# A change to a kernel

A Trainium2 kernel in raw Bass. Each change is traced through the code before it is run; then its result is given, and at the end why.

## The inputs

The reference program's inputs, by name, type and shape:

~~~text
x: float32 [6250, 128]
src: int32 [206250]
dst: int32 [206250]
edge_attr_16: float32 [206250, 16]
edge_attr_16_n2: float32 [206250, 16]
L0_gnn_weight: float32 [128, 128]
L0_gnn_bias: float32 [128]
L1_gnn_Wq: float32 [128, 64]
L1_gnn_Wang_k: float32 [128, 16]
L1_gnn_Wlin_k: float32 [128, 64]
L1_gnn_W1k: float32 [16, 64]
L1_gnn_b1k: float32 [64]
L1_gnn_W2k: float32 [64, 64]
L1_gnn_Wang_v: float32 [128, 16]
L1_gnn_Wlin_v: float32 [128, 128]
L1_gnn_W1v: float32 [16, 64]
L1_gnn_b1v: float32 [64]
L1_gnn_W2v: float32 [64, 128]
L1_gnn_Wdot: float32 [8, 8]
L1_gnn_Wout: float32 [128, 128]
~~~

## The kernel

This version passes the check below. Parts that the changes do not touch are left out, as marked.

~~~python
from contextlib import ExitStack
import numpy as np
import concourse.bass as bass
from concourse import mybir
F32 = mybir.dt.float32
BF16 = mybir.dt.bfloat16
F16 = mybir.dt.float16
I32 = mybir.dt.int32
F8 = mybir.dt.float8e4
FR = mybir.dt.float32r
U8 = mybir.dt.uint8
U16 = mybir.dt.uint16
# ... lines 13 to 15 left out
P = 128
D = 128
DQ = 64
H = 8
EA = 16
HID = 64
GT = 4
GE = GT * P
# ... lines 24 to 27 left out
ROW = D + 2 * H
EXACT = 63
SLOTS = 64
HI = 32
WT = 8
WE = WT * P
PER = 16
MARK = 2.0 ** -11
# ... lines 36 to 41 stand in the diff
    with eng.If(held == value):
        body()
def semaphores(nc, ctx):
    held = {}
    def sem(name):
        if name not in held:
            held[name] = ctx.enter_context(nc.semaphore(name))
        return held[name]
    return sem
def clear_spent(eng, spent):
    nums = sorted(spent)
# ... lines 53 to 68 left out
def program(nc, a, out):
    N = a["n_nodes"]
    NB = a["x"].shape[0] // P
    NP = NB * P
    TILES = a["src_cols"].shape[1]
    G = TILES // GT
    TRASH = NP * NB
    halves = [(0, NB // 2), (NB // 2, NB)]
    T_bytes = nc.dram_tensor("adjacency_bytes", [NP, P * SPAN], U8, kind="Internal").ap()
    T_full = nc.dram_tensor("adjacency_full", [(TRASH + WE) * P, 1], F32, kind="Internal").ap()
    parts = {kind: nc.dram_tensor(f"parts_{kind}", [2 * EA, G * GE], F32, kind="Internal").ap()
# ... lines 80 to 87 left out
    same_row = nc.dram_tensor("same_row", [1, G * GE], F32, kind="Internal").ap()
# ... lines 89 to 94 left out
    with ExitStack() as whole:
        def keep(name, shape, dt=F32):
            return whole.enter_context(nc.sbuf_tensor(name, shape, dt))
        ident = keep("ident", [P, P])
        dinv = keep("dinv", [P, NB])
        first_edge = keep("first_edge", [P, NB], I32)
        last_edge = keep("last_edge", [P, NB], I32)
        has_edges = keep("has_edges", [P, NB])
# ... lines 103 to 105 left out
        row_next = keep("row_next", [P, NB], I32)
        dinv_s = keep("dinv_s", [P, NB])
        src_s = keep("src_s", [P, TILES], I32)
# ... lines 109 to 117 stand in the diff
                     row_first, row_next, neg_table, keep_table, NB, G)
        with nc.sbuf_tensor("feats_hops", [P, NB, D], F32) as feats:
            propagate(nc, sem, a, T_bytes, crowded, 0, parts, q_first, ident, dinv_s, x_res, feats, by_block, NB, G)
            propagate_full(nc, sem, a, as_matrix(T_full), crowded, 1, in_order["feats"], ident, dinv, x_res, feats, by_block, NB, halves)
            first_layer(nc, a, sem, spent, NB, ident, x_res, feats, dinv_s, x1_table, q_first, q_place, q_table, G)
# ... lines 123 to 129 stand in the diff
            return ctx.enter_context(nc.sbuf_tensor("c_" + name, shape, dt))
# ... lines 131 to 148 stand in the diff
            nc.tensor.matmul(over[:, 0:1], ones[:], most[:], start=True, stop=True).then_inc(joined, 1)
# ... lines 150 to 163 stand in the diff
    M = -(-NB // 2)
    BATCH = 32
    NBATCH = P // BATCH
# ... lines 167 to 169 left out
    of_pair = [[b for b in (2 * m, 2 * m + 1) if b < NB] for m in range(M)]
    def gathered(m):
        return 16 * sum(len(of_pair[u]) for u in range(m % 2, m + 1, 2))
    stores = [[2 * len(of_pair[m]), 2 * len(of_pair[m])] for m in range(M)]
# ... lines 174 to 176 left out
    with ExitStack() as ctx:
        def sb(name, shape, kind=F32):
            return ctx.enter_context(nc.sbuf_tensor("lists_" + name, shape, kind))
# ... lines 180 to 200 stand in the diff
        count = sb("count", [P, NB])
        rows = [sb(f"rows{s}", [P, 2, GE], I32) for s in range(2)]
        runs = [sb(f"runs{s}", [P, 2, SLOTS, 2], I32) for s in range(2)]
        valid = [sb(f"valid{s}", [P, 2, SLOTS]) for s in range(2)]
        code = [sb(f"code{s}", [P, 2, SLOTS]) for s in range(2)]
        ci = [sb(f"ci{s}", [P, P], I32) for s in range(2)]
        odd_lo = [sb(f"odd_lo{s}", [P, P], I32) for s in range(2)]
        shift_lo = [sb(f"shift_lo{s}", [P, P], I32) for s in range(2)]
# ... lines 209 to 215 stand in the diff
        deg = sb("deg", [P, NB])
        root = sb("root", [P, NB])
        aside = sb("aside", [P, NB])
# ... lines 219 to 222 left out
        turn_ps = [ctx.enter_context(nc.psum_tensor(f"lists_turn_ps{s}", [P, 512], F32)) for s in range(2)]
        table_ps = [ctx.enter_context(nc.psum_tensor(f"lists_table_ps{s}", [P, 4, P], I32)) for s in range(2)]
        word_lo = [table_ps[s][:, 0, :] for s in range(2)]
# ... lines 226 to 232 stand in the diff
        pads_clear = sem("pads_clear")
        same_set = sem("same_set")
        same_out = sem("same_out")
        dve_prep = sem("dve_prep")
        signed = sem("counted")
        row_ready = sem("row_ready")
        rows_got = [sem("landed"), sem("landed1")]
        start_ready = sem("ready")
        runs_got = [sem("runs_got0"), sem("runs_got1")]
        coded = sem("operand_set")
        turned = sem("pe_for_dve")
        decoded = sem("psum_left_by_dve")
        hit = sem("masked")
        hot = sem("onehot")
        hot_used = sem("onehot_used")
        hot_by_pool = sem("hot_by_pool")
# ... lines 249 to 251 left out
        fin = sem("fin")
        rooted = sem("rooted")
        block = ctx.enter_context(nc.Block())
# ... lines 255 to 261 stand in the diff
                sp.dma_start(same_row.rearrange("o (p t) -> (o p) t", p=P), same_f[:]).then_inc(same_out, 16)
                for g in range(2 * M):
                    m, side = divmod(g, 2)
                    sp.wait_ge(evicted, (g + 1) * (STAGE // TILE))
                    for par, b in enumerate(of_pair[m]):
                        by_node = T.rearrange("(p b) s -> p b s", b=NB)[side * STAGE:(side + 1) * STAGE, b, :].rearrange(
                            "(i odd) (h l) -> odd h i l", odd=2, h=HI)
                        for odd in range(2):
                            q = (2 * odd + par) * HI
                            sp.dma_start(by_node[odd], staged[g % 3][q:q + HI, :, :]).then_inc(stored[g % 3], 16)
                for g in range(2 * M - 3, 2 * M):
                    sp.wait_ge(stored[g % 3], written(g))
                sp.wait_ge(same_out, 16)
            where(nc, sp, flag, value, body)
# ... lines 276 to 283 stand in the diff
                        act.wait_ge(signed, n_signed[0] - 1)
                    nc.scalar.activation(signs[n_signed[0] % 2][:, 0:n], src, ACT.Sign, bias=node_half[:, b:b + 1],
                                         scale=-1.0, accum_out=into[:, b:b + 1]).then_inc(signed, 1)
                    n_signed[0] += 1
                def count_rows(m):
                    for b in of_pair[m]:
                        sign(coarse[:], G, below_row, b)
                def count_inside(m, par):
                    sign(rows[m % 2][:, par, :], GE, below, of_pair[m][par])
                def evict(t):
                    g, at = divmod(t, STAGE // TILE)
                    n, last = divmod(t + 1, BATCH // TILE)
                    if last == 0:
                        act.wait_ge(hot_used, n)
                    else:
                        act.wait_ge(tiled, n * (BATCH // TILE - 1) + last)
# ... lines 300 to 307 stand in the diff
                                   rows_ps[t % 2][:, :, 0:4 * LO].rearrange("q s (r w) -> q s r w", w=LW)).then_inc(evicted, 1)
                for m in range(-5, M):
                    for part in range(4):
# ... lines 311 to 317 stand in the diff
                                act.wait_ge(rows_got[(m + 3) % 2], gathered(m + 3))
                            count_inside(m + 3, part - 1)
                act.wait_ge(fin, 1)
                nc.scalar.activation(root[:], deg[:], ACT.Sqrt).then_inc(rooted, 1)
            where(nc, act, flag, value, body)
# ... lines 323 to 366 stand in the diff
            where(nc, pool, flag, value, body)
        @block.vector
        def _(dve):
            def body():
                done = [0]
                def chain(ins):
                    done[0] += 1
                    ins.then_inc(dve_prep, 1)
                    dve.wait_ge(dve_prep, done[0])
                def find_row(m):
                    at = slice(2 * m, 2 * m + len(of_pair[m]))
                    dve.wait_ge(signed, signed_rows[m])
                    chain(nc.vector.tensor_scalar(row_raw[:, at], below_row[:, at], 0.5, G / 2 - 1.0, ALU.mult, ALU.add))
                    chain(nc.vector.tensor_scalar(row[:, at], row_raw[:, at], 0.0, None, ALU.max))
                    nc.vector.tensor_scalar(row_i[:, at], row_raw[:, at], 0.0, None, ALU.max).then_inc(row_ready, 1)
                def find_start(m):
                    at = slice(2 * m, 2 * m + len(of_pair[m]))
                    dve.wait_ge(signed, signed_inside[m])
# ... lines 385 to 388 left out
                def list_runs(m):
                    s = m % 2
                    dve.wait_ge(runs_got[s], gathered(m))
                    for par, b in enumerate(of_pair[m]):
                        ins = nc.vector.tensor_scalar(valid[s][:, par, :], runs[s][:, par, :, 1], node[:, b:b + 1], 0.0,
                                                      ALU.is_equal, ALU.add, accum_out=count[:, b:b + 1])
                        ins.then_inc(dve_prep, 1)
                        done[0] += 1
                    if len(of_pair[m]) == 1:
                        nc.vector.memset(valid[s][:, 1, :], 0.0).then_inc(dve_prep, 1)
                        done[0] += 1
                    dve.wait_ge(dve_prep, done[0])
# ... lines 401 to 405 left out
                    nc.vector.tensor_copy(code[s][:, 0:n, SLOTS - 1],
                                          self_code[:, 2 * m:2 * m + n]).then_inc(coded, 1)
                def decode(m):
                    s = m % 2
                    dve.wait_ge(turned, m + 1)
                    if m >= 2:
                        dve.wait_ge(hot, NBATCH * (m - 1))
                        dve.wait_ge(hot_by_pool, NBATCH * (m - 1))
# ... lines 414 to 416 left out
                    nc.vector.tensor_scalar(shift_lo[s][:], ci[s][:], 3, 3, ALU.bitwise_and, ALU.logical_shift_left)
                    nc.vector.tensor_scalar(word_hi[s], ci[s][:], 4, HW - 1, ALU.logical_shift_right, ALU.bitwise_and)
                    chain(nc.vector.tensor_scalar(shift_hi[s][:], ci[s][:], 12, 1, ALU.bitwise_and, ALU.logical_shift_left))
                    nc.vector.scalar_tensor_tensor(out=byte_lo[s], in0=odd_lo[s][:], scalar=BIT_SIXTEENTH, in1=shift_lo[s][:],
                                                   op0=ALU.bitwise_or, op1=ALU.logical_shift_left)
                    nc.vector.tensor_tensor(byte_hi[s][:], one_byte[:].to_broadcast([P, P]), shift_hi[s][:],
                                            ALU.logical_shift_left).then_inc(decoded, 1)
                def spread(v, d, n):
                    return v[:, d:d + BATCH].unsqueeze(2).to_broadcast([P, BATCH, n])
                def one_hots(m, j):
                    s, d, n = m % 2, j * BATCH, m * NBATCH + j
                    if j == 0:
                        dve.wait_ge(decoded, m + 1)
                    if n >= 2:
                        dve.wait_ge(hot, n - 1)
# ... lines 432 to 439 stand in the diff
                    nc.vector.tensor_tensor(hot_lo[n % 3][:], hit_lo[n % 2][:], spread(byte_lo[s], d, LW),
# ... lines 441 to 464 stand in the diff
                    for j in range(NBATCH):
                        if m >= 0:
# ... lines 467 to 474 stand in the diff
                nc.vector.tensor_copy(aside[:], aside_i[:]).then_inc(fin, 1)
                chain(nc.vector.tensor_scalar(has_edges[:], count[:], 1.0, None, ALU.is_ge))
                dve.wait_ge(fin, 1)
                chain(nc.vector.tensor_tensor(shift[:], start[:, 0:NB], aside[:], ALU.subtract))
                chain(nc.vector.tensor_tensor(shift[:], shift[:], has_edges[:], ALU.mult))
                chain(nc.vector.tensor_tensor(first_edge[:], shift[:], aside[:], ALU.add))
                chain(nc.vector.scalar_tensor_tensor(out=final[:], in0=start[:, 0:NB], scalar=-1.0, in1=count[:],
                                                     op0=ALU.add, op1=ALU.add))
                chain(nc.vector.tensor_scalar(last_edge[:], final[:], 0.0, None, ALU.max))
                dve.wait_ge(rooted, 1)
                chain(nc.vector.reciprocal(dinv[:], root[:]))
            where(nc, dve, flag, value, body)
# ... lines 487 to 493 stand in the diff
                    if m >= 2:
                        pe.wait_ge(decoded, m - 1)
                    nc.tensor.transpose(turn_ps[s][:, 0:P], code[s][:].rearrange("p two e -> p (two e)"),
                                        ident[:]).then_inc(turned, 1)
                def multiply(m, j):
                    n = m * NBATCH + j
                    pe.wait_ge(hot, n + 1)
                    pe.wait_ge(hot_by_pool, n + 1)
                    his = hot_hi[n % 3][:].rearrange("p i w -> p (i w)").bitcast(F8)
                    los = hot_lo[n % 3][:].rearrange("p i w -> p (i w)").bitcast(F8)
                    for i in range(BATCH):
# ... lines 505 to 523 left out
def build_adjacency(nc, sem, a, T_flat, dt, parts, flag, value, q_first, same_row, ident, dinv, first_edge, last_edge,
                    has_edges, NB, NP, G, TRASH):
    TILES = G * GT
# ... lines 527 to 532 left out
    T = T_flat[0:NP * NP, :].rearrange("(d s) o -> d (s o)", s=NP)
    tag = "half_" if dt == F16 else "full_"
    with ExitStack() as ctx:
        def sb(name, shape, kind=F32):
            return ctx.enter_context(nc.sbuf_tensor(tag + name, shape, kind))
# ... lines 538 to 556 left out
        ones = sb("ones", [P, P])
# ... lines 558 to 566 left out
        part = sb("part", [P, WT])
# ... lines 568 to 579 left out
        before = sb("before", [P, NB])
# ... lines 581 to 587 left out
        same_f = sb("same_f", [P, TILES])
        dst_p = sb("dst_p", [P, TILES], I32)
        old_p = sb("old_p", [P, TILES], I32)
# ... lines 591 to 595 left out
        cols_in = sem("cols_in")
        pool_const = sem("pool_const")
        pool_step = sem("pool_step")
        paused = sem("paused")
        dve_prep = sem("dve_prep")
        zeros_set = sem("zeros_set")
        cleared = sem("cleared")
        row_in = [sem("hbm_in0"), sem("hbm_in1")]
# ... lines 604 to 620 left out
        same_set = sem("same_set")
        same_out = sem("same_out")
        q_cleared = sem("q_cleared")
        block = ctx.enter_context(nc.Block())
        @block.sync
        def _(sp):
            def body():
                sp.dma_start(src_i[:], a["src_cols"]).then_inc(cols_in, 16)
                sp.dma_start(bit[:], a["bit"]).then_inc(cols_in, 16)
                sp.dma_start(per_bit[:], a["per_bit"]).then_inc(cols_in, 16)
                sp.dma_start(dst_i[:], a["dst_cols"]).then_inc(cols_in, 16)
                sp.dma_start(dst_p[:], a["dst"].rearrange("o (p t) -> (o p) t", p=P)).then_inc(cols_in, 16)
                sp.dma_start(old_p[:], a["dst_before"].rearrange("o (p t) -> (o p) t", p=P)).then_inc(cols_in, 16)
                sp.wait_ge(same_set, 1)
                sp.dma_start(same_row.rearrange("o (p t) -> (o p) t", p=P), same_f[:]).then_inc(same_out, 16)
# ... lines 636 to 638 left out
                def both_keys(edges, s):
                    sp.dma_start(keys[s][0:NBITS, :],
                                 a["src"][:, edges].to_broadcast([NBITS, WE])).then_inc(row_in[s], 16)
# ... lines 642 to 659 left out
        def _(act):
            def body():
# ... lines 662 to 674 left out
                def halve(s):
                    nc.scalar.activation(halfs[s][:], masked[:], ACT.Identity, scale=per_bit[:],
                                         bias=minus_half[:]).then_inc(halved, 1)
                act.wait_ge(masked_n, 1)
                halve(0)
                def stored(kind, row):
                    rows = parts[kind][row * EA:(row + 1) * EA, :]
                    return rows.rearrange("f e -> (f e)").rearrange("(p c) -> p c", p=P)
                STORES = [[(n, kind, part_n)] for part_n in range(2) for n, kind in enumerate(("sh", "ea"))]
                def count_side(k, s):
# ... lines 685 to 687 left out
                    for j in range(WT):
# ... lines 689 to 691 left out
                        nc.scalar.activation(unused[0][j % 2][:], equal[j % 2][0][:], ACT.Relu, scale=4.0,
                                             bias=level[:, j // 4:j // 4 + 1],
                                             accum_out=counts[s][0][:, j:j + 1]).then_inc(counted[0], 1)
# ... lines 695 to 716 left out
        def _(pool):
            def body():
# ... lines 719 to 731 left out
                for j in range(4):
                    nc.gpsimd.affine_select(out=order[:, j, :], in_=order[:, j, :], compare_op=ALU.is_ge,
                                            fill=1.0 + MARK, base=-P * j, pattern=[[1, GE]],
                                            channel_multiplier=-1).then_inc(pool_const, 1)
# ... lines 736 to 751 left out
        def _(dve):
            def body():
                n_small = [0]
                def chain(ins):
                    n_small[0] += 1
                    ins.then_inc(dve_prep, 1)
                    dve.wait_ge(dve_prep, n_small[0])
# ... lines 759 to 790 left out
                def count_own(k, s):
# ... lines 792 to 797 left out
                    for j in range(WT):
# ... lines 799 to 801 left out
                        nc.vector.scalar_tensor_tensor(
                            out=unused[1][j % 2][:], in0=equal[j % 2][1][:], scalar=(BITS - 1) / 4.0,
                            in1=order[:, j % 4, :], op0=ALU.is_gt, op1=ALU.mult,
                            accum_out=counts[s][1][:, j:j + 1]).then_inc(counted[1], 1)
# ... lines 806 to 887 left out
def propagate(nc, sem, a, T, flag, value, parts, q_first, ident, dinv, x_res, feats, by_block, NB, G):
# ... lines 889 to 909 left out
    with ExitStack() as ctx:
        def sb(name, shape, dt=F32):
            return ctx.enter_context(nc.sbuf_tensor(name, shape, dt))
# ... lines 913 to 940 left out
        scaled = sem("staged")
# ... lines 942 to 944 left out
        block = ctx.enter_context(nc.Block())
# ... lines 946 to 970 left out
        def _(sp):
            def body():
                sp.dma_start(x_res[:], by_block(a["x_s"])).then_inc(x_in, 16)
                sp.wait_ge(zeros_set, 1)
                for m in range(TOTAL):
# ... lines 976 to 990 left out
                    if n is not None:
                        sp.wait_ge(e_cast, n + 1)
                        sp.wait_ge(e_taken, n + 1)
                        for part in range(2):
                            for kind_n, kind in enumerate(("sh", "ea")):
                                rows = flat(parts[kind][part * EA:(part + 1) * EA, :])
# ... lines 997 to 1096 left out
        def _(pool):
            def body():
                nc.gpsimd.memset(zeros_q[:], 0.0).then_inc(zeros_set, 1)
            where(nc, pool, flag, value, body)
        @block.vector
        def _(dve):
            def body():
# ... lines 1104 to 1115 left out
                def spread(v, b, n):
                    return v[:, b:b + n].unsqueeze(2).to_broadcast([P, n, D])
# ... lines 1118 to 1192 left out
def propagate_full(nc, sem, a, T, flag, value, in_order, ident, dinv, x_res, feats, by_block, NB, halves):
# ... lines 1194 to 1202 left out
    with ExitStack() as ctx:
        def sb(name, shape, dt=F32):
            return ctx.enter_context(nc.sbuf_tensor("full_" + name, shape, dt))
# ... lines 1206 to 1222 left out
        looped = sem("staged")
# ... lines 1224 to 1227 left out
        block = ctx.enter_context(nc.Block())
# ... lines 1229 to 1233 left out
        def _(sp):
            def body():
                sp.dma_start(x_res[:], by_block(a["x"])).then_inc(x_in, 16)
                def hop(k):
                    for m in range(STEPS):
                        half, b = divmod(m, NB)
                        b0, b1 = halves[half]
                        if m >= RING or not first(k):
                            sp.wait_ge(t_used, k * STEPS + m - RING + 1)
                        sp.dma_start(ring[m % RING][:, 0:(b1 - b0) * P],
                                     T[b * P:(b + 1) * P, b0 * P:b1 * P]).then_inc(t_in[m % RING], 16)
                in_hops(sp, hop)
                sp.wait_ge(final, 3)
                sp.dma_start(in_order.rearrange("(p b) d -> p b d", b=NB), feats[:]).then_inc(kept, 16)
                sp.wait_ge(kept, 16)
                sp.dma_start(feats[:], by_block(in_order)).then_inc(kept, 16)
                sp.dma_start(x_res[:], by_block(a["x_s"])).then_inc(kept, 16)
                sp.wait_ge(kept, 48)
            where(nc, sp, flag, value, body)
# ... lines 1253 to 1290 left out
        def _(act):
            def body():
                def hop(k):
                    for half in range(2):
                        for c, (lo, n) in enumerate(chunks[half]):
                            if c % 2 == 0:
                                chunk_ready(act, k, half, c)
                                at = halves[half][0] * P + lo
                                nc.scalar.copy(HT[:, at:at + n], acc[c][:, 0:n]).then_inc(by_act, 1)
                in_hops(act, hop)
            where(nc, act, flag, value, body)
        @block.gpsimd
        def _(pool):
            def body():
                nc.gpsimd.memset(feats[:], 0.0).then_inc(cleared, 1)
                pool.wait_ge(cleared, 1)
                def hop(k):
                    for q, (b, n) in enumerate(quads):
                        pool.wait_ge(looped, k * NQ + q + 1)
                        nc.gpsimd.tensor_tensor(feats[:, b:b + n, :], feats[:, b:b + n, :], S1[q % 2][:, 0:n, :],
                                                ALU.add).then_inc(s1_added, 1)
                in_hops(pool, hop)
            where(nc, pool, flag, value, body)
        @block.vector
        def _(dve):
            def body():
# ... lines 1317 to 1321 left out
                def hop(k):
# ... lines 1323 to 1328 left out
                    for q, (b, n) in enumerate(quads):
# ... lines 1330 to 1338 left out
                        last = nc.vector.tensor_tensor(U[:, b:b + n, :], S1[q % 2][:, 0:n, :],
# ... lines 1340 to 1354 left out
def first_layer(nc, a, whole_sem, spent, NB, ident, x_res, feats, dinv, x1_table, q_out, q_place, q_table, G):
    Q = [(b, min(4, NB - b)) for b in range(0, NB, 4)]
    NQ = len(Q)
    with ExitStack() as ctx:
        def sb(name, shape, dt=F32):
            return ctx.enter_context(nc.sbuf_tensor(f"l0_{name}", shape, dt))
# ... lines 1361 to 1364 left out
        def sem(name):
            held = ctx.enter_context(nc.semaphore(f"l0_{name}"))
            spent.append(held.num)
            return held
# ... lines 1369 to 1403 left out
        block = ctx.enter_context(nc.Block())
# ... lines 1405 to 1431 left out
        def _(pool):
            nc.gpsimd.memset(wdot[:], 0.0).then_inc(wdot_clear, 1)
            nc.gpsimd.memset(eps[:], EPS).then_inc(const, 1)
            for q, (b0, n) in enumerate(Q):
                pool.wait_ge(q_kept, q + 1)
                for b in range(b0, b0 + n):
                    nc.gpsimd.indirect_dma_start(
                        q_out, bass.IndirectOffsetOnAxis(ap=q_place[:, b:b + 1], axis=0),
                        q_all[:, b, :], None).then_inc(q_scattered, 16)
            pool.wait_ge(mid_set, 3)
            pool.wait_ge(q_tabled, 16)
            nc.gpsimd.indirect_dma_start(
                mid_q[:], None, q_table,
                bass.IndirectOffsetOnAxis(ap=mid_ix[:, 0:1], axis=0)).then_inc(mid_got, 16)
# ... lines 1446 to 1523 left out
        def _(dve):
# ... lines 1525 to 1530 left out
            def measure(q):
# ... lines 1532 to 1536 left out
                for j in range(n):
                    last = nc.vector.scalar_tensor_tensor(
# ... lines 1539 to 1572 left out
def locate_edges(nc, a, spent, ident, dinv, first_edge, last_edge, has_edges, by_place, dinv_s, src_s, fpos, q_place, row_first,
# ... lines 1574 to 1577 left out
    with ExitStack() as ctx:
        def sb(name, shape, dt=F32):
            return ctx.enter_context(nc.sbuf_tensor(f"s_{name}", shape, dt))
# ... lines 1581 to 1585 left out
        iota = sb("iota", [P, P])
        same = sb("same", [P, B, P])
# ... lines 1588 to 1607 left out
        counted = ctx.enter_context(nc.semaphore("s_counted"))
# ... lines 1609 to 1615 left out
        spent.extend(held.num for held in (tiles_in, chain_in, counted, steps, small, kept, stored, scanned, turn_done, copied, src_in,
                                              place_set, ordered_done, src_set, *out_done, *back_in))
        block = ctx.enter_context(nc.Block())
        quads = [(b, min(4, B - b)) for b in range(0, B, 4)]
        @block.sync
        def _(sp):
            sp.dma_start(by_place["dinv"].rearrange("(p b) -> p b", b=NB), dinv[:]).then_inc(out_done[0], 16)
            sp.dma_start(src_raw[:], a["src_cols"]).then_inc(src_in, 16)
            sp.dma_start(tile_dst[:].rearrange("p b e -> p (b e)"), a["tile_dst"]).then_inc(tiles_in, 16)
            sp.dma_start(tile_old[:].rearrange("p b e -> p (b e)"), a["tile_old"]).then_inc(tiles_in, 16)
            sp.dma_start(chain_dst[:], a["chain_dst"]).then_inc(chain_in, 16)
            sp.dma_start(chain_old[:], a["chain_old"]).then_inc(chain_in, 16)
            sp.wait_ge(out_done[0], 16)
            sp.dma_start(ordered[0][:], by_place["dinv"].rearrange("(t i) -> t i", i=P)).then_inc(back_in[0], 16)
            sp.wait_ge(place_set, 1)
            sp.dma_start(by_place["q_place"].rearrange("(p b) -> p b", b=NB), q_place_f[:]).then_inc(out_done[1], 16)
            sp.wait_ge(out_done[1], 16)
            sp.dma_start(ordered[1][:], by_place["q_place"].rearrange("(t i) -> t i", i=P)).then_inc(back_in[1], 16)
            sp.wait_ge(kept, 2)
            for table, src in ((keep_table, keep), (neg_table, neg)):
                sp.dma_start(table.rearrange("r c -> (r c)").rearrange("(p f) -> p f", p=P), src[:]).then_inc(stored, 16)
            sp.wait_ge(stored, 32)
        @block.gpsimd
        def _(pool):
            nc.gpsimd.iota(iota_i[:], [[1, P]], base=0, channel_multiplier=0).then_inc(counted, 1)
        @block.tensor
        def _(pe):
            pe.wait_ge(back_in[0], 16)
            nc.tensor.transpose(order_ps[0][:, 0:NB], ordered[0][:], ident[0:NB, 0:NB]).then_inc(ordered_done, 1)
            pe.wait_ge(back_in[1], 16)
            nc.tensor.transpose(order_ps[1][:, 0:NB], ordered[1][:], ident[0:NB, 0:NB]).then_inc(ordered_done, 1)
            pe.wait_ge(scanned, 1)
            for n, (b0, size) in enumerate(quads):
                for j in range(size):
                    tr = nc.tensor.transpose(turned[n][:, j * P:(j + 1) * P], spot[:, b0 + j, :], ident[:])
                tr.then_inc(turn_done, 1)
        @block.scalar
        def _(act):
            for n, into in enumerate((dinv_s, q_place)):
                act.wait_ge(ordered_done, n + 1)
                nc.scalar.copy(into[:], order_ps[n][:, 0:NB]).then_inc(copied, 1)
            for n, (b0, size) in enumerate(quads):
                act.wait_ge(turn_done, n + 1)
                nc.scalar.copy(fpos[:, b0 * P:(b0 + size) * P], turned[n][:, 0:size * P]).then_inc(copied, 1)
            act.wait_ge(copied, len(quads) + 2)
# ... lines 1661 to 1663 left out
            def chain(ins):
                done[0] += 1
                ins.then_inc(small, 1)
                dve.wait_ge(small, done[0])
# ... lines 1668 to 1718 left out
def edge_attention(nc, a, whole_sem, spent, parts, x1_table, src_ix, q_first, same_row, neg_table, keep_table, sums_table, ident,
                   fpos, G):
    N = G // 2
    BATCH = 4
    before = list(spent)
# ... lines 1724 to 1728 left out
    K = 2 * GT
    with ExitStack() as ctx:
        def sb(name, shape, dt=F32):
            return ctx.enter_context(nc.sbuf_tensor(f"e_{name}", shape, dt))
        def pair(name, shape, dt=F32):
            return [sb(f"{name}{s}", shape, dt) for s in range(2)]
        def sem(name):
            held = ctx.enter_context(nc.semaphore(f"e_{name}"))
            spent.append(held.num)
            return held
# ... lines 1739 to 1750 left out
        ones = sb("ones", [P, 2 * H])
# ... lines 1752 to 1754 left out
        iota = sb("iota", [P, P])
# ... lines 1756 to 1759 left out
        same = pair("same", [P, GE])
# ... lines 1761 to 1808 left out
        block = ctx.enter_context(nc.Block())
# ... lines 1810 to 2232 left out
def last_layer(nc, a, whole_sem, spent, sums_table, next_table, x1_table, ident, row_first, row_next, has_edges, x_res, out,
# ... lines 2234 to 2239 left out
    TILES = G * GT
# ... lines 2241 to 2248 left out
        def sb(name, shape, dt=F32):
            return ctx.enter_context(nc.sbuf_tensor(f"o_{name}", shape, dt))
        def sem(name):
            return ctx.enter_context(nc.semaphore(f"o_{name}"))
        def pair(name, shape):
            return [sb(f"{name}{s}", shape) for s in range(2)]
        rows = sb("rows", [P, NB, ROW])
# ... lines 2256 to 2267 left out
        ones = sb("ones", [H, D])
        spread = sb("spread", [H, D])
# ... lines 2270 to 2272 left out
        scale = [fall[:, n, :, :] for n in range(2)]
# ... lines 2274 to 2298 left out
        block = ctx.enter_context(nc.Block())
# ... lines 2300 to 2491 left out
            def chain(ins):
                done[0] += 1
                ins.then_inc(chained, 1)
                dve.wait_ge(chained, done[0])
# ... lines 2496 to 2572 left out
    dst = np.concatenate([np.asarray(inputs["dst"], np.int32), fill])
    v = {k: np.asarray(x) for k, x in inputs.items()}
    half = padded // (2 * GE)
# ... lines 2576 to 2621 left out
~~~

## The check

Each version is built for the chip and then run in the instruction-level simulator with its race detector on. The run must end, and the outputs must be finite and agree with the reference within bounds. A version can fail by a data race, a semaphore race, a deadlock, NaN or inf, wrong values, a read of memory that it has not written, or a refusal by the build. The simulator fills memory that was never written with NaN and refuses most reads of bytes that still belong to an earlier tile.

## Change 1, to the kernel above

~~~diff
--- before.py
+++ after.py
@@ -36,6 +36,7 @@
 BIT_16 = 88
 BIT_SIXTEENTH = 24
 SPAN = 64
+EARLY_PAIRS = 2
 LOW = 4
 def where(nc, eng, flag, value, body):
     held = eng.value_load(flag[0:1, 0:1], min_val=0, max_val=1)
@@ -109,9 +110,19 @@
         fpos = keep("fpos", [P, a["tile_dst"].shape[1]])
         crowded = keep("crowded", [P, 1], I32)
         spent = []
-        find_crowded(nc, a, crowded, spent)
         sem = semaphores(nc, whole)
-        build_by_lists(nc, sem, a, T_bytes, crowded, 0, same_row, ident, dinv, first_edge, last_edge, has_edges, NB, NP, G)
+        with ExitStack() as lists:
+            def listed(name, shape, dt=F32):
+                return lists.enter_context(nc.sbuf_tensor("lists_" + name, shape, dt))
+            coarse = listed("coarse", [P, G], I32)
+            node = listed("node", [P, NB])
+            node_half = listed("node_half", [P, NB])
+            row_cells = 2 * -(-NB // 2)
+            rows_by = [listed("below_row", [P, row_cells]), listed("row_raw", [P, row_cells]), listed("row", [P, row_cells]),
+                       listed("row_i", [P, row_cells], I32)]
+            find_crowded(nc, a, crowded, spent, coarse, node, node_half, rows_by, NB, G)
+            build_by_lists(nc, sem, a, T_bytes, crowded, 0, same_row, ident, dinv, first_edge, last_edge, has_edges, coarse, node,
+                           node_half, rows_by, NB, NP, G)
         build_adjacency(nc, sem, a, T_full, F32, parts, crowded, 1, q_first, same_row, ident, dinv, first_edge,
                         last_edge, has_edges, NB, NP, G, TRASH)
         locate_edges(nc, a, spent, ident, dinv, first_edge, last_edge, has_edges, by_place, dinv_s, src_s, fpos, q_place,
@@ -123,7 +134,7 @@
         edge_attention(nc, a, sem, spent, parts, x1_table, src_s, q_first, same_row, neg_table, keep_table, sums_table, ident,
                        fpos, G)
         last_layer(nc, a, sem, spent, sums_table, next_table, x1_table, ident, row_first, row_next, has_edges, x_res, out, NB, N, G)
-def find_crowded(nc, a, crowded, spent):
+def find_crowded(nc, a, crowded, spent, coarse, node, node_half, rows_by, NB, G):
     TILES = a["dst"].shape[1] // P
     with ExitStack() as ctx:
         def sb(name, shape, dt=F32):
@@ -131,18 +142,39 @@
         dst = sb("dst", [P, TILES], I32)
         later = sb("later", [P, TILES], I32)
         same = sb("same", [P, TILES])
+        node_i = sb("node_i", [P, NB], I32)
+        signs = [sb(f"signs{n}", [P, G], BF16) for n in range(2)]
+        below_row, row_raw, row, row_i = rows_by
         most = sb("most", [P, 1])
         ones = sb("ones", [P, P])
         over = ctx.enter_context(nc.psum_tensor("c_over", [P, 512], F32))
         loaded = ctx.enter_context(nc.semaphore("c_loaded"))
         compared = ctx.enter_context(nc.semaphore("c_compared"))
         joined = ctx.enter_context(nc.semaphore("c_joined"))
-        spent.extend(held.num for held in (loaded, compared, joined))
+        coarse_in = ctx.enter_context(nc.semaphore("c_coarse_in"))
+        numbered = ctx.enter_context(nc.semaphore("c_numbered"))
+        signed = ctx.enter_context(nc.semaphore("c_signed"))
+        found = ctx.enter_context(nc.semaphore("c_found"))
+        spent.extend(held.num for held in (loaded, compared, joined, coarse_in, numbered, signed, found))
         block = ctx.enter_context(nc.Block())
         @block.sync
         def _(sp):
             sp.dma_start(dst[:], a["dst"].rearrange("o (p t) -> (o p) t", p=P)).then_inc(loaded, 16)
+            sp.dma_start(coarse[:], a["dst_coarse"].to_broadcast([P, G])).then_inc(coarse_in, 16)
             sp.dma_start(later[:], a["dst_later"].rearrange("o (p t) -> (o p) t", p=P)).then_inc(loaded, 16)
+        @block.gpsimd
+        def _(pool):
+            nc.gpsimd.iota(node_i[:], [[P, NB]], base=0, channel_multiplier=1).then_inc(numbered, 1)
+        @block.scalar
+        def _(act):
+            act.wait_ge(compared, 1)
+            nc.scalar.activation(signs[1][:, 0:1], ones[:, 0:1], ACT.Sign).then_inc(signed, 1)
+            act.wait_ge(coarse_in, 16)
+            act.wait_ge(numbered, 3)
+            for b in range(2 * EARLY_PAIRS):
+                act.wait_ge(signed, b)
+                nc.scalar.activation(signs[b % 2][:], coarse[:], ACT.Sign, bias=node_half[:, b:b + 1], scale=-1.0,
+                                     accum_out=below_row[:, b:b + 1]).then_inc(signed, 1)
         @block.tensor
         def _(pe):
             pe.wait_ge(compared, 3)
@@ -150,14 +182,26 @@
         @block.vector
         def _(dve):
             nc.vector.memset(ones[:], 1.0).then_inc(compared, 1)
+            dve.wait_ge(numbered, 1)
+            nc.vector.tensor_copy(node[:], node_i[:]).then_inc(numbered, 1)
+            dve.wait_ge(numbered, 2)
+            nc.vector.tensor_scalar(node_half[:], node[:], -0.5, None, ALU.add).then_inc(numbered, 1)
             dve.wait_ge(loaded, 32)
             nc.vector.tensor_tensor(same[:], dst[:], later[:], ALU.is_equal).then_inc(compared, 1)
             dve.wait_ge(compared, 2)
             nc.vector.tensor_reduce(most[:], same[:], AX.X, ALU.max).then_inc(compared, 1)
             dve.wait_ge(joined, 1)
             nc.vector.tensor_scalar(crowded[:], over[:, 0:1], 0.5, None, ALU.is_gt).then_inc(compared, 1)
+            at = slice(0, 2 * EARLY_PAIRS)
+            dve.wait_ge(signed, 1 + 2 * EARLY_PAIRS)
+            nc.vector.tensor_scalar(row_raw[:, at], below_row[:, at], 0.5, G / 2 - 1.0, ALU.mult, ALU.add).then_inc(found, 1)
+            dve.wait_ge(found, 1)
+            nc.vector.tensor_scalar(row[:, at], row_raw[:, at], 0.0, None, ALU.max).then_inc(found, 1)
+            nc.vector.tensor_scalar(row_i[:, at], row_raw[:, at], 0.0, None, ALU.max).then_inc(found, 1)
+            dve.wait_ge(found, 3)
             dve.wait_ge(compared, 4)
-def build_by_lists(nc, sem, a, T, flag, value, same_row, ident, dinv, first_edge, last_edge, has_edges, NB, NP, G):
+def build_by_lists(nc, sem, a, T, flag, value, same_row, ident, dinv, first_edge, last_edge, has_edges, coarse, node,
+                   node_half, rows_by, NB, NP, G):
     LW = -(-NB // 2)
     LO = LOW * LW
     HW = HI // 4
@@ -180,21 +224,14 @@
         dst_p = sb("dst_p", [P, G * GT], I32)
         old_p = sb("old_p", [P, G * GT], I32)
         same_f = sb("same_f", [P, G * GT])
-        coarse = sb("coarse", [P, G], I32)
         ones = sb("ones", [P, P])
-        node_i = sb("node_i", [P, NB], I32)
-        node = sb("node", [P, NB])
-        node_half = sb("node_half", [P, NB])
         self_code = sb("self_code", [P, NB])
         iota_lo = sb("iota_lo", [P, LW], I32)
-        iota_hi = sb("iota_hi", [P, 2 * HW], I32)
+        iota_hi = sb("iota_hi", [P, HW], I32)
         one_byte = sb("one_byte", [P, 1], I32)
         signs = [sb(f"signs{n}", [P, GE], BF16) for n in range(2)]
-        below_row = sb("below_row", [P, 2 * M])
+        below_row, row_raw, row, row_i = rows_by
         below = sb("below", [P, 2 * M])
-        row = sb("row", [P, 2 * M])
-        row_raw = sb("row_raw", [P, 2 * M])
-        row_i = sb("row_i", [P, 2 * M], I32)
         inside = sb("inside", [P, 2 * M])
         start = sb("start", [P, 2 * M])
         start_i = sb("start_i", [P, 2 * M], I32)
@@ -209,7 +246,7 @@
         shift_hi = [sb(f"shift_hi{s}", [P, P], I32) for s in range(2)]
         byte_hi = [sb(f"byte_hi{s}", [P, P], I32) for s in range(2)]
         hit_lo = [sb(f"hit_lo{s}", [P, BATCH, LW], I32) for s in range(2)]
-        hit_hi = [sb(f"hit_hi{s}", [P, BATCH, 2 * HW], I32) for s in range(2)]
+        hit_hi = [sb(f"hit_hi{s}", [P, BATCH, HW], I32) for s in range(2)]
         hot_lo = [sb(f"hot_lo{s}", [P, BATCH, LW], I32) for s in range(3)]
         hot_hi = [sb(f"hot_hi{s}", [P, BATCH, 4 * HW], I32) for s in range(3)]
         staged = [sb(f"staged{s}", [P, STAGE // 2, LOW * SPAN], U8) for s in range(3)]
@@ -226,7 +263,6 @@
         byte_lo = [table_ps[s][:, 1, :] for s in range(2)]
         word_hi = [table_ps[s][:, 2, :] for s in range(2)]
         cols_in = sem("cols_in")
-        coarse_in = sem("hbm_in0")
         pool_step = sem("pool_step")
         pool_const = sem("pool_const")
         hot_clear = sem("cleared")
@@ -255,7 +291,6 @@
         @block.sync
         def _(sp):
             def body():
-                sp.dma_start(coarse[:], a["dst_coarse"].to_broadcast([P, G])).then_inc(coarse_in, 16)
                 sp.dma_start(dst_p[:], a["dst"].rearrange("o (p t) -> (o p) t", p=P)).then_inc(cols_in, 16)
                 sp.dma_start(old_p[:], a["dst_before"].rearrange("o (p t) -> (o p) t", p=P)).then_inc(cols_in, 16)
                 sp.wait_ge(same_set, 1)
@@ -276,8 +311,6 @@
         @block.scalar
         def _(act):
             def body():
-                act.wait_ge(coarse_in, 16)
-                act.wait_ge(dve_prep, 3)
                 n_signed = [0]
                 def sign(src, n, into, b):
                     if n_signed[0] >= 2:
@@ -300,8 +333,8 @@
                     if at == 0 and g >= 3:
                         act.wait_ge(stored[g % 3], written(g - 3))
                     half = TILE // 2
-                    if t == 0:
-                        act.wait_ge(pads_clear, 3)
+                    if at == 0 and g < 3:
+                        act.wait_ge(pads_clear, g + 1)
                     spans = staged[g % 3][:, at * half:(at + 1) * half, :].rearrange("q n c -> q (n c)").bitcast(U16)
                     spans = spans.rearrange("q (s r w) -> q s r w", s=2, w=SPAN // 2)
                     nc.scalar.copy(spans[:, :, :, 0:LW],
@@ -311,7 +344,7 @@
                         if m >= 0:
                             for i in range(P // TILE // 4):
                                 evict((m * 4 + part) * (P // TILE // 4) + i)
-                        if part == 0 and m + 5 < M:
+                        if part == 0 and EARLY_PAIRS <= m + 5 < M:
                             count_rows(m + 5)
                         if part in (1, 2) and 0 <= m + 3 < M and part - 1 < len(of_pair[m + 3]):
                             if part == 1:
@@ -323,44 +356,54 @@
         @block.gpsimd
         def _(pool):
             def body():
-                nc.gpsimd.iota(node_i[:], [[P, NB]], base=0, channel_multiplier=1).then_inc(pool_const, 1)
+                def fetch_rows(m):
+                    if m >= EARLY_PAIRS:
+                        pool.wait_ge(row_ready, m + 1 - EARLY_PAIRS)
+                    for par, b in enumerate(of_pair[m]):
+                        nc.gpsimd.indirect_dma_start(
+                            rows[m % 2][:, par, :], None, a["dst"].rearrange("o (g e) -> (o g) e", e=GE),
+                            bass.IndirectOffsetOnAxis(ap=row_i[:, b:b + 1], axis=0)).then_inc(rows_got[m % 2], 16)
+                def fetch_runs(m):
+                    pool.wait_ge(start_ready, m + 1)
+                    if m >= 2:
+                        pool.wait_ge(coded, m - 1)
+                    for par, b in enumerate(of_pair[m]):
+                        nc.gpsimd.indirect_dma_start(
+                            runs[m % 2][:, par, :, :].rearrange("p e two -> p (e two)"), None, a["pairs"],
+                            bass.IndirectOffsetOnAxis(ap=start_i[:, b:b + 1], axis=0)).then_inc(runs_got[m % 2], 16)
+                fetch_rows(0)
                 nc.gpsimd.memset(ones[:], 1.0).then_inc(pool_step, 1)
                 nc.gpsimd.iota(iota_lo[:], [[1, LW]], base=0, channel_multiplier=0).then_inc(pool_const, 1)
-                nc.gpsimd.iota(iota_hi[:], [[1, 2 * HW]], base=0, channel_multiplier=0).then_inc(pool_const, 1)
+                nc.gpsimd.iota(iota_hi[:], [[1, HW]], base=0, channel_multiplier=0).then_inc(pool_const, 1)
                 nc.gpsimd.iota(aside_i[:], [[P, NB]], base=G * GE, channel_multiplier=1).then_inc(pool_const, 1)
                 pool.wait_ge(pool_step, 1)
                 nc.gpsimd.affine_select(out=ident[:], in_=ones[:], compare_op=ALU.is_equal, fill=0.0, base=0,
                                         pattern=[[1, P]], channel_multiplier=-1).then_inc(pool_const, 1)
+                fetch_rows(1)
                 for s in range(3):
                     nc.gpsimd.memset(hot_hi[s][:], 0).then_inc(hot_clear, 1)
                 def hot_hi_of(m, j):
                     s, d, n = m % 2, j * BATCH, m * NBATCH + j
+                    if n == 0:
+                        pool.wait_ge(hot_clear, 3)
                     if n >= 3:
                         pool.wait_ge(hot_used, n - 2)
                     pool.wait_ge(hit, 2 * n + 2)
-                    nc.gpsimd.tensor_tensor(hot_hi[n % 3][:, :, 0:2 * HW], hit_hi[n % 2][:],
-                                            byte_hi[s][:, d:d + BATCH].unsqueeze(2).to_broadcast([P, BATCH, 2 * HW]),
-                                            ALU.mult).then_inc(hot_by_pool, 1)
-                for m in range(M + 4):
+                    for half in range(2):
+                        rows_of = slice(half * SLOTS, (half + 1) * SLOTS)
+                        ins = nc.gpsimd.tensor_tensor(
+                            hot_hi[n % 3][rows_of, :, half * HW:(half + 1) * HW], hit_hi[n % 2][rows_of, :, :],
+                            byte_hi[s][rows_of, d:d + BATCH].unsqueeze(2).to_broadcast([SLOTS, BATCH, HW]), ALU.mult)
+                    ins.then_inc(hot_by_pool, 1)
+                for m in range(2, M + 4):
                     if m >= 4:
                         hot_hi_of(m - 4, 0)
-                    if m < M:
-                        pool.wait_ge(row_ready, m + 1)
-                        for par, b in enumerate(of_pair[m]):
-                            nc.gpsimd.indirect_dma_start(
-                                rows[m % 2][:, par, :], None, a["dst"].rearrange("o (g e) -> (o g) e", e=GE),
-                                bass.IndirectOffsetOnAxis(ap=row_i[:, b:b + 1], axis=0)).then_inc(rows_got[m % 2], 16)
+                    if m < M + 2:
+                        fetch_runs(m - 2)
                     if m >= 4:
                         hot_hi_of(m - 4, 1)
-                    if 2 <= m < M + 2:
-                        u = m - 2
-                        pool.wait_ge(start_ready, u + 1)
-                        if u >= 2:
-                            pool.wait_ge(coded, u - 1)
-                        for par, b in enumerate(of_pair[u]):
-                            nc.gpsimd.indirect_dma_start(
-                                runs[u % 2][:, par, :, :].rearrange("p e two -> p (e two)"), None, a["pairs"],
-                                bass.IndirectOffsetOnAxis(ap=start_i[:, b:b + 1], axis=0)).then_inc(runs_got[u % 2], 16)
+                    if m < M:
+                        fetch_rows(m)
                     if m >= 4:
                         for j in range(2, NBATCH):
                             hot_hi_of(m - 4, j)
@@ -432,8 +475,8 @@
                         dve.wait_ge(hot_by_pool, n - 1)
                     nc.vector.tensor_tensor(hit_lo[n % 2][:], iota_lo[:].unsqueeze(1).to_broadcast([P, BATCH, LW]),
                                             spread(word_lo[s], d, LW), ALU.is_equal).then_inc(hit, 1)
-                    nc.vector.tensor_tensor(hit_hi[n % 2][:], iota_hi[:].unsqueeze(1).to_broadcast([P, BATCH, 2 * HW]),
-                                            spread(word_hi[s], d, 2 * HW), ALU.is_equal).then_inc(hit, 1)
+                    nc.vector.tensor_tensor(hit_hi[n % 2][:], iota_hi[:].unsqueeze(1).to_broadcast([P, BATCH, HW]),
+                                            spread(word_hi[s], d, HW), ALU.is_equal).then_inc(hit, 1)
                     if n >= 3:
                         dve.wait_ge(hot_used, n - 2)
                     dve.wait_ge(hit, 2 * n + 1)
@@ -441,24 +484,18 @@
                                             ALU.mult).then_inc(hot, 1)
                 signed_rows, signed_inside, n = {}, {}, 0
                 for m in range(-5, M):
-                    if m + 5 < M:
+                    if EARLY_PAIRS <= m + 5 < M:
                         n += len(of_pair[m + 5])
                         signed_rows[m + 5] = n
                     if 0 <= m + 3 < M:
                         n += len(of_pair[m + 3])
                         signed_inside[m + 3] = n
-                dve.wait_ge(pool_const, 1)
-                chain(nc.vector.tensor_copy(node[:], node_i[:]))
-                chain(nc.vector.tensor_scalar(node_half[:], node[:], -0.5, None, ALU.add))
+                def clear_pads(s):
+                    nc.vector.memset(staged[s][:].rearrange("q n c -> q (n c)").bitcast(I32), 0).then_inc(pads_clear, 1)
                 chain(nc.vector.tensor_scalar(self_code[:], node[:], -float(LATE), None, ALU.add))
                 chain(nc.vector.memset(one_byte[:], BIT_16))
-                for s in range(3):
-                    nc.vector.memset(staged[s][:].rearrange("q n c -> q (n c)").bitcast(I32), 0).then_inc(pads_clear, 1)
-                dve.wait_ge(cols_in, 32)
-                nc.vector.tensor_tensor(same_f[:], dst_p[:], old_p[:], ALU.is_equal).then_inc(same_set, 1)
-                dve.wait_ge(pool_const, 5)
-                dve.wait_ge(hot_clear, 3)
-                chain(nc.vector.tensor_scalar(iota_hi[SLOTS:P, :], iota_hi[SLOTS:P, :], -HW, None, ALU.add))
+                clear_pads(0)
+                clear_pads(1)
                 for m in range(-4, M):
                     if 0 <= m + 1 < M:
                         list_runs(m + 1)
@@ -467,8 +504,15 @@
                             one_hots(m, j)
                         if j == 0 and 0 <= m + 2 < M:
                             find_start(m + 2)
-                        if j == 0 and m + 4 < M:
+                        if j == 0 and EARLY_PAIRS <= m + 4 < M:
                             find_row(m + 4)
+                    if m == -2:
+                        clear_pads(2)
+                    if m == 0:
+                        dve.wait_ge(cols_in, 32)
+                        nc.vector.tensor_tensor(same_f[:], dst_p[:], old_p[:], ALU.is_equal).then_inc(same_set, 1)
+                    if m == -1:
+                        dve.wait_ge(pool_const, 4)
                     if 0 <= m + 1 < M:
                         decode(m + 1)
                 chain(nc.vector.tensor_scalar(deg[:], count[:], 1.0, None, ALU.add))
@@ -487,7 +531,7 @@
         @block.tensor
         def _(pe):
             def body():
-                pe.wait_ge(pool_const, 5)
+                pe.wait_ge(pool_const, 4)
                 def turn(m):
                     s = m % 2
                     pe.wait_ge(coded, m + 1)
~~~

### Trace

1. Hunks in order.
 - Constant `EARLY_PAIRS = 2`.
 - `program`: a `lists` stack holds coarse, node, node_half and rows_by (below_row, row_raw, row, row_i) across `find_crowded` and `build_by_lists`.
 - `find_crowded`: adds node_i, signs, four semaphores, the coarse DMA, a Pool iota, ACT signs for blocks 0..3, and DVE row finding for columns 0:4.
 - `build_by_lists` buffers: seven allocations and node_i go; iota_hi and hit_hi shrink from 16 to 8 words; coarse_in goes.
 - SP: the coarse DMA goes.
 - ACT: two start waits go; the pads wait becomes per stage; count_rows starts at pair 2.
 - Pool: fetch_rows/fetch_runs are reordered, and hot_hi is written in two partition halves.
 - DVE: hit_hi width, signed counts, prologue, late clear_pads(2), late same_f, pool_const 4.
 - PE: pool_const 4.

2. Early block, numbers. `numbered` goes 1 (iota), 2 (copy after wait 1), 3 (node_half after wait 2). ACT waits 3 and `coarse_in` 16, a semaphore of its own with a single DMA. Each read of node_i, node, node_half and coarse has its writer behind a wait. `loaded` still needs the full 32 from two DMAs.

3. ACT signs. The first activation writes signs[1][:, 0:1] from ones after `compared` 1; signed=1. b=0 waits 0 and writes signs[0], signed=2. b=1 waits 1, so the first write of signs[1] is over. b=2 waits 2, so b=0 is over. b=3 waits 3. The total is 5, and DVE waits `1 + 2 * EARLY_PAIRS` = 5 before reading below_row[:, 0:4]. `found` goes 1 with a wait, then 2 and 3, with a final wait of 3. row, row_raw and row_i are thus complete for pairs 0 and 1 before the block ends.

4. Are these buffers still alive, with the right shapes? `row_cells = 2 * -(-NB // 2)` equals 2*M. The `lists` stack outlives both calls, and the duplicate "lists_" names were removed. Space falls: hit_hi alone sheds 2*32*8*4 = 2048 bytes per partition. The four new semaphores follow the pattern of loaded/compared/joined and enter `spent`. The body of `clear_spent` and the allocator are not printed, so number reuse cannot be checked here and no fault can rest on it.

5. Removed waits. `coarse_in` 16 and `dve_prep` 3 on ACT guarded coarse and node_half, now filled by the earlier block. DVE's `pool_const` 1 guarded node_i, which moved too. pool_const is now iota_lo 1, iota_hi 2, aside_i 3, ident 4; PE waits 4 before transposing with ident. DVE waits 4 at m=-1, before decode(0) and before one_hots(0,0), its first reader of iota_lo and iota_hi.

6. Signed counting. In the ACT order, m=-5 and -4 do nothing. m=-3 does count_rows(2) (signed 2), then count_inside(0) (4). m=-2 does count_rows(3) (6), then count_inside(1) (8). The DVE table, with `EARLY_PAIRS <= m + 5 < M`, gives signed_rows[2]=2, signed_inside[0]=4, signed_rows[3]=6, signed_inside[1]=8. The two match, and near the end both use the same bounds.

7. row_ready. The first find_row is pair 2, so fetch_rows(2) waits `m + 1 - EARLY_PAIRS` = 1; pair m waits m-1. Does fetch_rows(2) overwrite rows[0] while ACT reads it? At DVE m=-2, find_start(0) waits signed 4 before find_row(2) increments row_ready, so count_inside(0) is finished. For pair k+4, find_start(k+2) precedes find_row(k+4) likewise. rows_got[0] therefore cannot receive pair 2's increments before ACT has passed its wait for 32. fetch_rows(0) and (1) write fresh buffers with row_i from step 3.

8. Pool order against deadlock, first trips. Pool m=2: fetch_runs(0) needs start_ready 1, from DVE m=-2, needing rows(0) only. fetch_rows(2) then needs row_ready 1. Pool m=3: fetch_runs(1) needs DVE m=-1, which first runs list_runs(0) on runs already fetched. Pool m=4: hot_hi_of(0,0) needs hit 2. fetch_runs(2) needs find_start(2), placed after one_hots(0,0); that needs signed_inside[2] and so rows(2), fetched at Pool m=2. hot_hi_of(0,1) follows, then fetch_rows(4) with row_ready 3.

9. Middle and last trips. At Pool m=k+4, fetch_runs(k+2) needs DVE past one_hots(k,0), whose hot_by_pool threshold 4k-1 is below the 4k+1 already issued. ACT must have done count_inside(k+2) in its m=k-1, whose rows were requested at Pool m=k+2. coded k+1 comes from list_runs(k), which also frees that runs slot. The last runs fetch is Pool m=M+1 for pair M-1; the loop ends at M+3 with hot_hi of pair M-1. No cycle forms.

10. hot_hi contents. Previously iota_hi minus 8 on partitions 64:128 matched only columns 8:16, while partitions 0:64 matched only 0:8 because word_hi is masked to HW-1. The new writes touch exactly [0:64, 0:8] and [64:128, 8:16]; everything else stays at the memset zero. `hot_clear` 3 is waited at n=0, and PE reads after hot_by_pool. iota_hi without a shift is right for both halves. Shapes agree: [64,32,8] for output, hit_hi slice and broadcast byte_hi. All operands are SBUF I32, starting at 0 or 64 alike.

11. Only the second half increments hot_by_pool. Could PE or DVE proceed while partitions 0:64 are unfinished? The Trainium skill on the GPSIMD engine says an instruction completes only when all eight cores have signalled, idle cores included, and that each core takes instructions in order. Its warning concerns a next Pool instruction reading another core's partitions; these two halves are disjoint and read only DVE outputs. Each core therefore reaches the second instruction's signal after its share of the first. A core idle in the second only sends a dummy, whose write-drain meaning is not spelled out, so this keeps a small risk.

12. Pads. clear_pads(0) and (1) run before the loop, (2) at m=-2, giving 1, 2, 3. ACT waits g+1 at the first tile of stages 0, 1 and 2; stage 3 onward waits `stored`. The later tiles of a stage follow on ACT after that wait. Stage 2 belongs to pair 1, well after m=-2.

13. Late same_f. SP holds at `same_set` 1 until DVE finishes its j loop at m=0. Does DVE's m=0 need a staged store? Pair 0 evicts stages 0 and 1; `stored` first matters at stage 3, in pair 1. find_start(2) and find_row(4) need ACT's m=-1 only. SP is released before anything waits on it. cols_in 32 is full for both DMAs, and same_out is still awaited.

14. Weighing: no ordering or value fault was found. The riskiest new access is the unsignalled half write of hot_hi and read of hit_hi on partitions 0:64; it is closed by `ins.then_inc(hot_by_pool, 1)` on the following Pool instruction, which completes across all cores. Rows-buffer reuse is closed by find_start before find_row. The forecast is that the version passes.

Verdict before the run: it passes the check (chance of passing: 86 in 100).

### Result

The version failed with a data race.

~~~text
RaceCondition: Serialization hazard (Pool instruction with Q7 core 4 reading SBUF partitions 64-79 then Pool instruction with Q7 core 0 reading SBUF partitions 64-79): the earlier instruction completes at semaphore $118 >= 64 and engine Pool has only waited for $118 >= 32 when the current instruction issues; two Q7 cores both reading, or both writing, the same 16 SBUF partitions at the same time can corrupt data and hang the Pool engine (seen on trn2 hardware). Make the Pool engine wait for the earlier instruction's completion before it issues the current one.
Earlier instruction:
I-1119 :  PL DMACopy out=[dt.int32@lists_rows1_set+512:[[1024, 128], [1, 512]]] in=[dt.int32@in_dst_set:[[512, 404], [1, 512]], dt.int32@lists_row_i_set+7:[[50, 128], [1, 1]], R[Pool_last_index_1117]] queue=qPoolDynamic mode=Copy oob_is_err=True cce_op=AluOpType.bypass single_packet=False ant_dge_precooked=False  update:S[landed1]+=16
Current instruction:
I-1123 :  PL TensorTensor out=[dt.int32@lists_hot_hi0_set+65544:[[1024, 64], [32, 32], [1, 8]]] in=[dt.int32@lists_hit_hi0_set+16384:[[256, 64], [1, 256]], dt.int32@lists_byte_hi0_set+8192:[[128, 64], [1, 32], [0, 8]]] op=AluOpType.mult  update:S[hot_by_pool]++1
~~~

## Trying a fix

The message sets a row gather of an odd pair (`landed1`, offsets `row_i` on 128 partitions, so Q7 core 4 reads 64-79) against the second half of `hot_hi_of` (start partition 64, so core 0 reads 64-79). Its 64 is the count after both odd pairs 1 and 3: `fetch_rows(3)` ends Pool trip 3, and `hot_hi_of(0, 0)` follows in trip 4, with only 32 known. The slice `rows_of`, new in the change, sets this off; step 11 compared only the two halves. `fetch_runs` slips the same way through `start_i`, and each gather issued after a second half meets it in reverse. A repair can wait for outstanding gathers before a second half, and for `hot_by_pool` before a gather. Waits keep the narrow `hit_hi` and both half writes; one full-partition write would need the old width.

~~~diff
--- before.py
+++ after.py
@@ -357,7 +357,17 @@
         def _(pool):
             def body():
+                owed, issued = {}, [0]
+                def halves_done():
+                    if issued[0] > 0:
+                        pool.wait_ge(hot_by_pool, issued[0])
+                def gathers_done():
+                    for held, count in owed.values():
+                        pool.wait_ge(held, count)
+                    owed.clear()
                 def fetch_rows(m):
                     if m >= EARLY_PAIRS:
                         pool.wait_ge(row_ready, m + 1 - EARLY_PAIRS)
+                    halves_done()
+                    owed[("rows", m % 2)] = (rows_got[m % 2], gathered(m))
                     for par, b in enumerate(of_pair[m]):
                         nc.gpsimd.indirect_dma_start(
@@ -368,4 +378,6 @@
                     if m >= 2:
                         pool.wait_ge(coded, m - 1)
+                    halves_done()
+                    owed[("runs", m % 2)] = (runs_got[m % 2], gathered(m))
                     for par, b in enumerate(of_pair[m]):
                         nc.gpsimd.indirect_dma_start(
@@ -391,4 +403,6 @@
                     pool.wait_ge(hit, 2 * n + 2)
                     for half in range(2):
+                        if half == 1:
+                            gathers_done()
                         rows_of = slice(half * SLOTS, (half + 1) * SLOTS)
                         ins = nc.gpsimd.tensor_tensor(
@@ -396,4 +410,5 @@
                             byte_hi[s][rows_of, d:d + BATCH].unsqueeze(2).to_broadcast([SLOTS, BATCH, HW]), ALU.mult)
                     ins.then_inc(hot_by_pool, 1)
+                    issued[0] = n + 1
                 for m in range(2, M + 4):
                     if m >= 4:
~~~

Every switch between full-partition gathers and the half starting at 64 now has a completion wait, in both directions. `gathered(m)` counts both gathers of a pair, and only the newest count per semaphore is awaited. The waits depend on instructions Pool has already issued, so they add no cycle. The constants are covered through `pool_const` 4, `hot_clear` and `hit`. The remaining risk is the unsignalled first half, which PE reads after the second half's increment; the first fault may have hidden a complaint there. Chance of passing: 80 in 100.

The patched version passed the check.

The run confirms that the two groups of waits clear the reported hazard and bring no deadlock; neither group was tested alone. It was in the simulator, not on a chip. The patch cures the fault, giving up the overlap of gathers with the neighbouring second halves. "one full-partition write would need the old width" is false: a narrow `hit_hi` can be broadcast to both halves if each half's bytes are zeroed where unwanted.

## Why change 1 failed

The settled rule is that the Q7 cores of a Pool compute instruction count from the start partition of its operand, and the GPSIMD page of the Trainium skill says that consecutive Pool instructions are no barrier between cores. Before the change one multiply started at partition 0, so its cores matched those of the gathers and no wait was needed. The hazard is real on trn2, so a chip is exposed to corruption or a hang.

The trace in hindsight. Step 10 passed the new operands as "starting at 0 or 64 alike" without asking which core serves partition 64. Step 11 assumed fixed ownership. Counted from the start, cores 0-3 serve both halves and cores 4-7 serve neither, so its core that works in the first half and is idle in the second does not exist, though the same cores do take both halves in order.

Steps 8 and 9 ordered gathers and multiplies for deadlock only. The failing version's loop has no Pool wait on `rows_got` or `runs_got` between a gather and the next second half, nor one on `hot_by_pool` before a gather. The patched version adds both kinds.

Step 9 also credits 4k+1 to `hot_by_pool`. The last of those increments needs `hit` from `one_hots(k,0)` itself, so only 4k are available there; the threshold 4k-1 is still met.

To carry over. Count the Q7 cores of every Pool compute instruction from the start partition of its operand, and recount them when a change moves that start, as a split into partition slices does. Then check that no Pool instruction still in flight, an indirect DMA's offset read included, has another core on the same 16 partitions with both cores reading, or both writing, them.
